# A change to a kernel

A Trainium2 kernel in raw Bass. Each change is traced through the code before it is run; then its result is given, and at the end why.

## The inputs

The reference program's inputs, by name, type and shape:

~~~text
L0_attn_x: float32 [16, 1024, 512]
L0_attn_Wq: float32 [512, 512]
L0_attn_bq: float32 [512]
L0_attn_Wk: float32 [512, 512]
L0_attn_bk: float32 [512]
L0_attn_Wv: float32 [512, 512]
L0_attn_bv: float32 [512]
L0_attn_Wo: float32 [512, 512]
L0_attn_bo: float32 [512]
L0_ffn_gate_w: float32 [8, 512]
L0_ffn_w1: float32 [8, 512, 512]
L0_ffn_b1: float32 [8, 512]
L0_ffn_w2: float32 [8, 512, 512]
L0_ffn_b2: float32 [8, 512]
~~~

## The kernel

This version passes the check below. Parts that the changes do not touch are left out, as marked.

~~~python
from contextlib import ExitStack
import numpy as np
import concourse.bass as bass
import concourse.mybir as mybir
F32 = mybir.dt.float32
F32R = mybir.dt.float32r
I32 = mybir.dt.int32
ALU = mybir.AluOpType
ACT = mybir.ActivationFunctionType
AXX = mybir.AxisListType.X
P = 128
# ... lines 12 to 17 stand in the diff
E = 8
EH = E // 2
DH = D // 2
HW = DH + EH
# ... lines 22 to 24 left out
CREDIT = 2
NBANK = 6
# ... lines 27 to 32 left out
HEADS_OF_PASSES = [(g, j) for a in range(2) for h in range(2) for g in (2 * a, 2 * a + 1) for j in (2 * h, 2 * h + 1)]
NUM_ROWS = [((2 * a + col // 2) * HPG + 2 * h + col % 2) * HD + e for h in range(2) for a in range(2)
            for col in range(HPG) for e in range(HD)]
def scores_of(c):
    return [("S", (c, j)) for j in range(HPG)]
# ... lines 38 to 60 left out
USES = ring_uses()
BANK = {u: n % NBANK for n, u in enumerate(USES)}
# ... lines 63 to 69 left out
def uses_of(parts):
    if parts == ("attn",):
        return ring_uses_alone()
    return [u for u in USES if u[0] != "SKIP" and part_of(*u) in parts]
def per_bank(parts):
# ... lines 75 to 82 stand in the diff
        return self.parts == ("attn",)
    def bank(self, u):
        return BANK_ALONE[u] if self.alone() else BANK[u]
    def lin(self, k, off, c=0):
        return self.i * (2 * k) + (k * off + c)
    def before(self, k):
        return self.base[k] if isinstance(self.i, int) else self.i * (2 * per_bank(ALL)[k]) + self.base[k]
    def use(self, u):
        k = self.bank(u)
        rank = sum(self.bank(v) == k for v in uses_of(self.parts)[:uses_of(self.parts).index(u)])
        n = self.base[k] + rank
        return n if isinstance(self.i, int) else self.i * (2 * per_bank(ALL)[k]) + n
    def claimed(self, u):
        return self.use(u) + CREDIT
    def freed(self, u):
        return self.use(u) + (1 + CREDIT)
    def filled(self, u):
        return self.use(u) + 1
def banks_of(*kinds):
    return sorted({BANK[u] for u in USES if u[0] in kinds})
class Sem:
    def __init__(self, handle, credit=0):
        self.handle, self.credit = handle, credit
    def at(self, n):
        n = n + self.credit
        assert not isinstance(n, int) or n > 0, "a wait that holds from the start"
        return n
CHOOSE_STEPS, SHIFTED, Z_LINKS = 19, 2, 6
def attention(nc, ctx, io, n_blocks, keepers, capacity):
    z_all, ident, ones, keep, any_kept = (keepers[n] for n in ("z_all", "ident", "ones", "keep", "any_kept"))
    x_t = io["x"].rearrange("(n p) d -> n p d", p=P)
# ... lines 114 to 120 stand in the diff
    def ps(name, shape):
        return ctx.enter_context(nc.psum_tensor(name, shape, F32))[:]
    def sem(name, credit=0):
        return Sem(ctx.enter_context(nc.semaphore(name)), credit)
# ... lines 125 to 133 left out
    q_div = sb("q_div", [P, 2, KD, BT])
    k_t = sb("k_t", [P, 2, KD, BT])
    k_sum = sb("k_sum", [P, KD, BT])
    k_carry = sb("k_carry", [P, KD])
    e_tmp = sb("e_tmp", [P, 2, BT])
# ... lines 139 to 145 stand in the diff
    res = sb("res", [P, 2, D])
    den = sb("den", [P, BT // 2])
# ... lines 148 to 154 stand in the diff
    head_cols = sb("head_cols", [P, 2, HD])
    spread = sb("spread", [P, 2, P], F32R)
    bias = sb("bias", [P, 2, KD])
# ... lines 158 to 176 left out
    count = sb("count", [P, 6, E])
    top_prob = sb("top_prob", [P, 8 * TPB])
    z_a = sb("z_a", [P, TPB, E])
    z_b = sb("z_b", [P, TPB, E])
    neg_half = sb("neg_half", [P, TPB])
# ... lines 182 to 188 stand in the diff
        return ap.to_broadcast([ap.shape[0], ap.shape[1], n])
    def repeat(ap, n):
        return ap.unsqueeze(1).to_broadcast([ap.shape[0], n, ap.shape[1]])
    stages = {"wk_t": k_t[:, 0], "wq_t": q_raw, "wv_t": v_tok, "wo_t": k_t[:, 1], "wo": q_div[:, 0]}
    split_of = {"wk_t": w_k, "wq_t": w_q, "wv_t": w_v, "wo_t": w_o}
    BY_COLUMNS = ("wk_t", "wq_t")
    SPLITS = [(name, g) for g in range(KD) for name in BY_COLUMNS] + [("wv_t", None), ("wo_t", None)]
    LOADS = SPLITS[:-2] + [("wo", None)] + SPLITS[-2:]
    w_load = {(name, g): sem(f"load_{name}{'' if g is None else g}") for name, g in LOADS}
    ready = {name: sem(f"ready_{name}") for name in split_of}
    col_load, row_load, ident_set, const_set = (sem("col_load"), sem("row_load"), sem("ident_set"),
# ... lines 200 to 206 stand in the diff
    gate_columns = {"wv_t": lambda ap: ap[:, :, :, DH:HW],
                    "wo_t": lambda ap: ap.rearrange("p k h w -> p (k h) w")[:, :, DH:HW]}
    def weights(name, g):
        stage, w = stages[name], split_of[name]
        if name in BY_COLUMNS:
            cols = slice(g * P, (g + 1) * P)
# ... lines 213 to 228 left out
    def split_high(act, name, g=None):
        act.wait_ge(w_load[name, g].handle, 16)
        stage, parts = weights(name, g)
        act.activation(parts[0], stage, ACT.Copy).then_inc(high_split.handle, 1)
    def split_low(dve, name, g=None):
        dve.wait_ge(high_split.handle, SPLITS.index((name, g)) + 1)
        stage, parts = weights(name, g)
# ... lines 236 to 249 left out
    def set_from_constants(dve):
        dve.wait_ge(const_set.handle, CONSTS)
        rows = row_of_group.rearrange("p (s h j) -> p s h j", s=2, h=2)
# ... lines 253 to 264 left out
        dve.tensor_copy(g_sum, num_ps[:, 1, 0:E]).then_inc(ready["wo_t"].handle, 1)
        dve.tensor_copy(g_bo, num_ps[:, 1, E:2 * E]).then_inc(ready["wo_t"].handle, 1)
# ... lines 267 to 274 left out
    def sum_columns(pe):
        pe.wait_ge(bias_set.handle, BIASES)
        pe.wait_ge(const_set.handle, CONSTS)
        for f in range(KD):
            mm = pe.matmul(num_ps[:, 1, 0:2 * E], ones, gates[:, f, :], start=f == 0, stop=f == KD - 1)
        mm.then_inc(gate_sums.handle, 1)
# ... lines 281 to 284 left out
        pool.affine_select(out=ident, in_=ident, compare_op=ALU.not_equal, fill=1.0, base=0,
                           pattern=[[-1, P]], channel_multiplier=1).then_inc(ident_set.handle, 1)
    def set_constants(pool):
        n = [2]
        def link(ins):
            ins.then_inc(const_set.handle, 1)
# ... lines 291 to 299 stand in the diff
        link(pool.affine_select(out=head_of_row, in_=head_of_row, compare_op=ALU.is_ge, fill=0.0, base=HD - 1,
                                pattern=[[HD, HPG]], channel_multiplier=-1))
        link(pool.memset(head_cols, 0.0))
# ... lines 303 to 308 left out
        for g in range(KD):
            link(pool.affine_select(out=row_of_group, in_=row_of_group, compare_op=ALU.not_equal, fill=1.0,
                                    base=-g * HD, pattern=[[-1, 2 * 2 * HPG]], channel_multiplier=1))
# ... lines 312 to 314 left out
    full = [sem(f"ring_full{k}") for k in range(NBANK)]
    free = [sem(f"ring_free{k}", CREDIT) for k in range(NBANK)]
    x_load = [sem(f"x_load{c}") for c in range(TPB)]
    xf_load, rows_out, rows_load = sem("xf_load"), sem("rows_out"), sem("rows_load")
    res_load = [sem(f"res_load{n}") for n in range(2)]
    stored = [sem(f"stored{n}", 16) for n in range(2)]
    x_stat, x_aggr, x_var, x_rstd, x_centred, x_normed = (sem("x_stat"), sem("x_aggr"), sem("x_var"),
                                                          sem("x_rstd"), sem("x_centred"), sem("x_normed"))
# ... lines 323 to 329 stand in the diff
    o_hi, o_lo, res_bias = sem("o_hi"), sem("o_lo", CREDIT), sem("res_bias")
    x1_stat, x1_aggr = sem("x1_stat", CREDIT), sem("x1_aggr")
    gx_link, gx_done, z_link, z_done = sem("gx_link"), sem("gx_done", CREDIT), sem("z_link"), sem("z_done", CREDIT)
    waited = {e.engine: sem(f"waited_{n}") for n, e in enumerate((nc.sync, nc.vector, nc.gpsimd))}
# ... lines 334 to 336 left out
    base_m1 = [int(k < TPB) for k in range(NBANK)]
    base_0 = [a + b for a, b in zip(base_m1, per_bank(("proj", "turn")))]
    def base_at(t):
        return [a + b * t for a, b in zip(base_0, per_bank(ALL))]
# ... lines 341 to 363 stand in the diff
    z_rstd, z_last = sem("z_rstd"), sem("z_last")
    scratch = (den, rden_high.bitcast(F32))
    PARTS = [(0, 8), (8, 16), (16, 24), (24, n_blocks - 3), (n_blocks - 3, n_blocks - 1), (n_blocks - 1, n_blocks)]
    def part_begun(t):
        return [m for m, (a, b) in enumerate(PARTS[:4]) if b == t]
# ... lines 369 to 374 left out
    def _(sp):
# ... lines 376 to 390 left out
        def spread_moments(st):
# ... lines 392 to 397 left out
            rows = moments_dram[a % 2].rearrange("(o p) c s -> o (p c s)", o=1).to_broadcast([P, P * TPB * 2])
            sp.dma_start(x_rows.rearrange("q p c s -> q (p c s)"), rows).then_inc(rows_load.handle, 16)
        def send_keys(b, c):
            if (b, c) not in KEY_TILES:
                return
            n = KEY_TILES.index((b, c))
            sp.wait_ge(keys_turned.handle, n + 1)
            if n > 1:
                sp.wait_ge(keys_in[n % 2].handle, 16 * HPG * (n // 2))
            sp.dma_start(keys_dram[n % 2], k_turned).then_inc(keys_out.handle, 16)
        def fetch_keys(b, c):
            if (b, c) not in KEY_TILES:
                return
            n = KEY_TILES.index((b, c))
# ... lines 412 to 418 stand in the diff
                             ).then_inc(keys_in[n % 2].handle, 16)
        def load_res(st, off, c):
            if not (off == 0 and c < 2 and isinstance(st.i, int)):
                sp.wait_ge(stored[c % 2].handle, stored[c % 2].at(st.lin(TPB // 2 * 16, off, c // 2 * 16)))
                sp.sem_inc(waited[sp.engine].handle, 1)
                sp.wait_ge(x1_stat.handle, x1_stat.at(st.lin(TPB, off, c - 1)))
# ... lines 425 to 427 left out
        def store(st, c):
            u = ("O", (c, 1))
            sp.wait_ge(free[st.bank(u)].handle, st.freed(u))
# ... lines 431 to 433 left out
        def body(st):
# ... lines 435 to 447 left out
            for c in range(TPB):
                last = c == TPB - 1
                nxt = (t + 1, 0) if last else (t, c + 1)
                if c == 0 and not st.alone():
# ... lines 452 to 455 left out
                    if st.has("turn"):
                        load_features(st)
                if c == 1 and not st.alone():
                    send_keys(t, 2)
                if not st.has("proj") and c:
# ... lines 461 to 472 stand in the diff
                    send_keys(t + 1, 0)
                    fetch_keys(t + 1, 0)
                if last and t == n_blocks - 2:
                    send_keys(t + 1, 1)
                    fetch_keys(t + 1, 1)
# ... lines 478 to 483 left out
        for s in stored:
            sp.wait_ge(s.handle, s.at(n_blocks * TPB // 2 * 16))
            sp.sem_inc(waited[sp.engine].handle, 1)
    @block.tensor
    def _(pe):
        def turn_first(c):
            pe.wait_ge(free[c].handle, free[c].at(0))
            pe.wait_ge(x_normed.handle, x_normed.at(c + 1))
            for k in range(KD):
                mm = pe.transpose(ring[:, c, k * P:(k + 1) * P], x_tok[:, c, k * P:(k + 1) * P], ident)
            mm.then_inc(full[c].handle, 1)
        def project(st, kind, g):
# ... lines 496 to 500 left out
            for k in range(KD):
                for a, b in ((0, 0), (0, 1), (1, 0)):
                    mm = pe.matmul(bank, w[a][:, k, g * P:(g + 1) * P], xt[b][:, k, :],
# ... lines 504 to 506 left out
        def two_halves(st, kind, c, rows, w):
            for h in range(2):
# ... lines 509 to 515 left out
                for k, a, b in terms:
                    if st.alone() and a == 1 and n == 2 * KD:
                        pe.wait_ge(o_lo.handle, o_lo.at(st.lin(TPB, st.off, c + 1)))
                    mm = pe.matmul(bank[:, 0:HW], rows[a](k), w[b][:, k, h, :],
# ... lines 520 to 522 left out
        def chunks(st, c, *places):
            for kind, j in chunks_of(c, *places):
                name = f"w{kind.lower()}_t"
                if name in BY_COLUMNS and not st.has("attn"):
                    pe.wait_ge(ready[name].handle, j + 1)
                elif j == 0 and not st.has("attn"):
                    pe.wait_ge(ready[name].handle, READY[name])
                if kind != "V":
                    project(st, kind, j)
                else:
                    two_halves(st, "V", j, [lambda k, h=h: xt[h][:, k, j * P:(j + 1) * P] for h in range(2)], w_v)
        def denominators(st):
# ... lines 535 to 537 left out
            pe.wait_ge(prod.handle, prod.at(st.lin(KD, st.off + 1, KD)))
            for g in range(KD):
                for s in range(2):
                    mm = pe.matmul(bank[g * HD:(g + 1) * HD, 0:BT // 2], head_cols[:, s],
                                   k_sum[:, g, s * BT // 2:(s + 1) * BT // 2], start=s == 0, stop=s == 1,
                                   tile_position=(0, g * HD))
            mm.then_inc(full[st.bank(u)].handle, 1)
        def spread_reciprocals(st):
            pe.wait_ge(rden_parts.handle, rden_parts.at(st.lin(1, st.off + 1, 1)))
            for g in range(KD):
                pe.wait_ge(free[BANK[("R", g)]].handle, st.claimed(("R", g)))
            for s in range(2):
                for g in range(KD):
                    k, rows = BANK[("R", g)], slice(g * HD, (g + 1) * HD)
                    mm = pe.matmul(ring[:, k, s * BT // 2:(s + 1) * BT // 2], spread[rows, s], rden[rows],
                                   start=True, stop=True, skip_group_check=True, tile_position=(g * HD, 0))
# ... lines 554 to 605 stand in the diff
                for c in range(TPB):
                    turn_first(c)
                return
            for c in range(TPB):
                last = c == TPB - 1
                if proj:
                    if c == 0 and not attn:
                        for k in range(TPB):
# ... lines 614 to 629 stand in the diff
                    sum_columns(pe)
                if c == 2 and proj:
                    denominators(st)
                if not last and attn:
                    scores(st, st.off, c + 1)
                if last and proj:
                    scores(st, st.off + 1, 0)
                if proj:
                    chunks(st, c, 2, 3)
# ... lines 639 to 649 stand in the diff
        run(pe, body)
        for m in range(len(PARTS)):
            pe.wait_ge(chosen.handle, chosen.at((m + 1) * CHOOSE_STEPS - 1))
            mm = pe.matmul(ring[:, 0, 0:E], ones, count[:, m], start=m == 0, stop=m == len(PARTS) - 1)
        mm.then_inc(counted.handle, 1)
    @block.scalar
    def _(act):
        def relu_exp(st, kind, g):
            u, m = (kind, g), kind == "K"
            act.wait_ge(full[st.bank(u)].handle, st.filled(u))
            bank = ring[:, st.bank(u)]
            if g:
                act.wait_ge(free[BANK[(kind, g - 1)]].handle, st.freed((kind, g - 1)))
            else:
                for k in banks_of(kind):
                    act.wait_ge(free[k].handle, free[k].at(st.before(k)))
# ... lines 666 to 669 left out
        def split_first_high(c):
            act.wait_ge(full[c].handle, full[c].at(1))
            act.activation(xt[0][:, :, c * P:(c + 1) * P], ring[:, c].rearrange("p (k t) -> p k t", k=KD),
                           ACT.Copy).then_inc(xt_hi.handle, 1)
        def split_x_high(st, c):
            act.wait_ge(full[BANK[("V", (c, 1))]].handle, st.filled(("V", (c, 1))))
# ... lines 676 to 684 stand in the diff
        def chunks(st, c, *places):
            for kind, j in chunks_of(c, *places):
                if kind != "V":
                    relu_exp(st, kind, j)
        def body(st):
            attn, proj, turns = (st.has(p) for p in ALL)
            if not attn and not proj:
                for c in range(TPB):
                    split_first_high(c)
# ... lines 694 to 699 stand in the diff
                if last and turns:
                    split_x_high(st, 0)
                    split_x_high(st, 1)
# ... lines 703 to 713 stand in the diff
                    act.wait_ge(full[st.bank(u)].handle, st.filled(u))
                    for m in part_begun(st.off - 1):
                        act.wait_ge(chosen.handle, (m + 1) * CHOOSE_STEPS)
# ... lines 717 to 723 stand in the diff
                if proj:
                    chunks(st, c, 2, 3)
                if last and turns:
# ... lines 727 to 730 left out
        def split_first():
            for name, g in SPLITS[1:2 * KD]:
                split_high(act, name, g)
            act.wait_ge(bias_set.handle, BIASES)
        load_biases(act)
        split_high(act, "wk_t", 0)
        run(act, body, split_first)
        exponential(act, 5)
    @block.vector
    def _(dve):
# ... lines 741 to 747 stand in the diff
            dve.wait_ge(full[st.bank(u)].handle, st.filled(u))
            bank = ring[:, st.bank(u)]
            dve.wait_ge(phi_exp.handle, phi_exp.at(st.lin(2 * KD, st.off + 1, phi_index(kind, g) + 1)))
            par = (st.off + 1) % 2
            out = k_t[:, par, g] if m else q_raw[:, g]
            dve.scalar_tensor_tensor(out, bank, bias[:, m, g:g + 1], e_tmp[:, m], ALU.add, ALU.max).then_inc(free[st.bank(u)].handle, 1)
        def key_sums(st, g):
            par = (st.off + 1) % 2
            out = k_t[:, par, g]
            n = st.lin(KD, st.off + 1, g + 1)
            dve.wait_ge(free[BANK[("K", g)]].handle, st.freed(("K", g)))
            start = 0.0 if par == 0 else k_carry[:, g:g + 1]
            dve.tensor_tensor_scan(k_sum[:, g], out, out, start, ALU.add, ALU.max).then_inc(k_scan.handle, 1)
# ... lines 761 to 770 left out
        def chunks(st, c, *places):
            for kind, j in chunks_of(c, *places):
                if kind == "V":
                    values(st, j)
                else:
                    phi(st, kind, j)
                if kind == "K":
                    key_sums(st, j)
        def turn_keys(b, c):
            if (b, c) not in KEY_TILES:
                return
            n = KEY_TILES.index((b, c))
            if n:
                dve.wait_ge(keys_out.handle, 16 * n)
            dve.transpose(k_turned.rearrange("p j (g b) -> p g j b", g=KD),
                          k_t[:, b % 2, :, c * P:(c + 1) * P].rearrange("p g (j a) -> p g j a", j=HPG)
                          ).then_inc(keys_turned.handle, 1)
# ... lines 788 to 798 left out
        def split_first_low(c):
            dve.wait_ge(xt_hi.handle, xt_hi.at(c + 1))
            t = slice(c * P, (c + 1) * P)
            dve.tensor_tensor(xt[1][:, :, t], ring[:, c].rearrange("p (k t) -> p k t", k=KD),
                              xt[0].bitcast(F32)[:, :, t], ALU.subtract).then_inc(free[c].handle, 1)
# ... lines 804 to 808 left out
        def moments(st, tiles):
            a = st.off + 2
            for c in tiles:
                dve.wait_ge(x_load[c].handle, x_load[c].at(st.lin(16, a, 16)))
                dve.bn_stats(stats[:, c], x_tok[:, c]).then_inc(x_stat.handle, 1)
            if tiles[0] == 0:
                dve.wait_ge(gx_done.handle, gx_done.at(st.lin(1, a - 1)))
            for c in tiles:
# ... lines 817 to 827 stand in the diff
        def residual(st, c):
            if c == 0:
                dve.wait_ge(z_done.handle, z_done.at(st.lin(1, st.off)))
            dve.wait_ge(res_bias.handle, res_bias.at(st.lin(TPB, st.off, c + 1)))
            for h in range(2):
                u = ("O", (c, h))
                dve.wait_ge(full[st.bank(u)].handle, st.filled(u))
                bank = ring[:, st.bank(u)]
                cols = slice(h * DH, (h + 1) * DH)
                dve.tensor_tensor(res[:, c % 2, cols], bank[:, 0:DH], res[:, c % 2, cols], ALU.add)
                dve.tensor_tensor(gate_o[:, c, h * EH:(h + 1) * EH], bank[:, DH:HW],
                                             g_bo[:, h * EH:(h + 1) * EH], ALU.add).then_inc(free[st.bank(u)].handle, 1)
        def residual_moments(st, c):
            dve.wait_ge(free[st.bank(("O", (c, 1)))].handle, st.freed(("O", (c, 1))))
            dve.bn_stats(stats1[:, c], res[:, c % 2]).then_inc(x1_stat.handle, 1)
            dve.wait_ge(x1_stat.handle, x1_stat.at(st.lin(TPB, st.off, c + 1)))
# ... lines 844 to 928 left out
        def body(st):
# ... lines 930 to 938 left out
            for c in range(TPB):
                last = c == TPB - 1
# ... lines 941 to 943 left out
                if c < 2 and attn and proj:
                    turn_keys(st.off, c + 1)
                if last and proj:
                    divide(st)
# ... lines 948 to 960 stand in the diff
                if c == 2 and proj:
# ... lines 962 to 977 stand in the diff
                    turn_keys(st.off + 1, 1)
                if c == 2 and proj:
                    dve.wait_ge(rden_hi.handle, rden_hi.at(st.lin(1, st.off + 1, 1)))
                    dve.scalar_tensor_tensor(rden, rden_high.bitcast(F32), lo_rows, den,
                                             ALU.mult, ALU.add).then_inc(rden_parts.handle, 1)
# ... lines 983 to 989 left out
                if proj:
                    chunks(st, c, 2, 3)
                if last and turns:
                    split_x_low(st, 3)
                if last and not attn:
                    split_low(dve, "wo_t")
# ... lines 996 to 1003 stand in the diff
                    for m in part_begun(st.off - 1):
                        choose(m, range(6, 13))
                if last and proj:
# ... lines 1007 to 1027 left out
    def _(pool):
# ... lines 1029 to 1048 left out
        def linked(s, st, off, per):
            n = [0]
            def link(ins):
                n[0] += 1
                ins.then_inc(s.handle, 1)
                pool.wait_ge(s.handle, s.at(st.lin(per, off, n[0])))
            return link
        def gate_in(st):
            b = (st.off + 1) % 2
            link = linked(gx_link, st, st.off + 1, 3)
# ... lines 1059 to 1070 left out
        def logits(st):
            b = st.off % 2
            link = linked(z_link, st, st.off, Z_LINKS)
# ... lines 1074 to 1090 left out
        def chunks(st, c, *places):
            for use in chunks_of(c, *places):
                if use in PRODUCTS:
                    products(st, use[1])
        def body(st):
# ... lines 1096 to 1099 left out
            for c in range(TPB):
                last = c == TPB - 1
# ... lines 1102 to 1125 left out
def experts(nc, io, n_blocks, keepers):
    wts, keep, any_kept, moments, ident = (keepers[n] for n in ("z_all", "keep", "any_kept", "moments", "ident"))
    out_b = io["out"].rearrange("(n c p) d -> n p c d", c=TPB, p=P)
    with ExitStack() as ctx:
        def sb(name, shape, dt=F32):
            return ctx.enter_context(nc.sbuf_tensor(name, shape, dt))[:]
        def sem(name, credit=0):
            return Sem(ctx.enter_context(nc.semaphore(name)), credit)
# ... lines 1134 to 1144 left out
        pt = ctx.enter_context(nc.psum_tensor("e_pt", [P, TPB, 512], F32))[:]
        ph = ctx.enter_context(nc.psum_tensor("e_ph", [P, 2, 512], F32))[:]
        py = ctx.enter_context(nc.psum_tensor("e_py", [P, 2, 512], F32))[:]
# ... lines 1148 to 1168 left out
        def _(sp):
            def body(i):
                sp.wait_ge(out_store.handle, out_store.at(i * 16))
                sp.sem_inc(passed[sp.engine].handle, 1)
                sp.dma_start(acc, out_b[i, :, :, :]).then_inc(x1_load.handle, 16)
                def load(n, uses, e, idx):
                    sp.wait_ge(y_added.handle, y_added.at((idx - 1) * TPB))
                    sp.sem_inc(passed[sp.engine].handle, 1)
                    for dst, src in ((w1[:, n], io["w1_t"]), (w2[:, n], io["w2_t"])):
                        sp.dma_start(dst, src[e, :, :].rearrange("(k p) d -> p k d", p=P)
                                     ).then_inc(w_load[n].handle, 16)
                    with nc.allow_non_contiguous_dma("a column of biases"):
                        sp.dma_start(b1[:, n], io["b1"][e, :].rearrange("(k p) -> p k", p=P)
                                     ).then_inc(w_load[n].handle, 16)
                    sp.dma_start(b2[:, n], io["b2"][bass.ds(e, 1), :].to_broadcast([P, D])
                                 ).then_inc(w_load[n].handle, 16)
                over_experts(sp, i, load)
                sp.wait_ge(y_added.handle, y_added.at((i + 1) * (E * TPB)))
                sp.sem_inc(passed[sp.engine].handle, 1)
                sp.dma_start(out_b[i, :, :, :], acc).then_inc(out_store.handle, 16)
# ... lines 1189 to 1194 left out
        def _(dve):
            def body(i):
                tiles = bass.ds(i * TPB, TPB)
                dve.wait_ge(x1_load.handle, x1_load.at((i + 1) * 16))
                dve.sem_inc(passed[dve.engine].handle, 1)
                dve.tensor_copy(mom, moments[:, tiles, :]).then_inc(copied.handle, 1)
                dve.tensor_tensor(wt, wts[:, tiles, :], keep.unsqueeze(1).to_broadcast([P, TPB, E]),
                                               ALU.mult).then_inc(copied.handle, 1)
                dve.wait_ge(copied.handle, copied.at((i + 1) * 2))
                dve.sem_inc(passed[dve.engine].handle, 1)
                for c in range(TPB):
                    dve.tensor_scalar(norm[:, c], acc[:, c], mom[:, c, 0:1], mom[:, c, 1:2],
                                                   ALU.subtract, ALU.mult).then_inc(normed.handle, 1)
                def add(n, uses, e, idx):
                    for c in range(TPB):
                        m = idx * TPB + c
                        dve.wait_ge(y_full.handle, y_full.at(m + 1))
                        dve.sem_inc(passed[dve.engine].handle, 1)
                        dve.wait_ge(y_added.handle, y_added.at(m))
                        dve.sem_inc(passed[dve.engine].handle, 1)
                        dve.tensor_tensor(y_b, py[:, c % 2], b2[:, n], ALU.add).then_inc(y_bias.handle, 1)
                        dve.wait_ge(y_bias.handle, y_bias.at(m + 1))
                        dve.sem_inc(passed[dve.engine].handle, 1)
                        dve.scalar_tensor_tensor(acc[:, c], y_b, wt[:, c, bass.ds(e, 1)], acc[:, c],
                                                               ALU.mult, ALU.add).then_inc(y_added.handle, 1)
                over_experts(dve, i, add)
# ... lines 1221 to 1223 left out
        def _(pe):
            def body(i):
                for c in range(TPB):
# ... lines 1227 to 1229 left out
                    for k in range(KD):
                        mm = pe.transpose(pt[:, c, k * P:(k + 1) * P], norm[:, c, k * P:(k + 1) * P], ident)
                    mm.then_inc(turned.handle, 1)
                def expert(n, uses, e, idx):
                    for g in range(KD):
# ... lines 1235 to 1238 left out
                        for k in range(KD):
                            mm = pe.matmul(ph[:, g % 2], w1[:, n, k, g * P:(g + 1) * P], xt[:, k],
# ... lines 1241 to 1253 left out
            def body(i):
                for c in range(TPB):
                    act.wait_ge(turned.handle, turned.at(i * TPB + c + 1))
                    act.activation(xt[:, :, c * P:(c + 1) * P],
                                                    pt[:, c].rearrange("p (k t) -> p k t", k=KD), ACT.Copy).then_inc(turned_out.handle, 1)
                def hidden(n, uses, e, idx):
                    for g in range(KD):
                        act.wait_ge(h_full.handle, h_full.at(idx * KD + g + 1))
                        act.activation(hid[:, g], ph[:, g % 2], ACT.Silu, bias=b1[:, n, g:g + 1]).then_inc(h_out.handle, 1)
                over_experts(act, i, hidden)
# ... lines 1264 to 1268 left out
        def sb(name, shape, dt=F32):
            return keep.enter_context(nc.sbuf_tensor(name, shape, dt))[:]
# ... lines 1271 to 1297 left out
~~~

## The check

Each version is built for the chip and then run in the instruction-level simulator with its race detector on. The run must end, and the outputs must be finite and agree with the reference within bounds. A version can fail by a data race, a semaphore race, a deadlock, NaN or inf, wrong values, a read of memory that it has not written, or a refusal by the build. The simulator fills memory that was never written with NaN and refuses most reads of bytes that still belong to an earlier tile.

## Change 1, to the kernel above

~~~diff
--- before.py
+++ after.py
@@ -12,6 +12,7 @@
 HEADS, HD = 16, 32
 D = HEADS * HD
 KD = D // P
+HT = P // 2
 HPG = P // HD
 TPB = 4
 BT = TPB * P
@@ -75,8 +76,8 @@
     return [sum(BANK[u] == k for u in uses_of(parts)) for k in range(NBANK)]
 ALL = ("attn", "proj", "turn")
 class Step:
-    def __init__(self, i, off, parts, base):
-        self.i, self.off, self.parts, self.base = i, off, parts, base
+    def __init__(self, i, off, parts, base, prev=None):
+        self.i, self.off, self.parts, self.base, self.prev = i, off, parts, base, prev
     def has(self, part):
         return part in self.parts
     def alone(self):
@@ -114,7 +115,7 @@
     x_feat = io["x_t"].rearrange("(k p) t -> p k t", p=P)
     moments_dram = nc.dram_tensor("moments_rows", (2, P, TPB, 2), F32, kind="Internal").ap()
     keys_dram = nc.dram_tensor("keys_turned", (2, P, TPB, P), F32, kind="Internal").ap()
-    KEY_TILES = [(b, c) for b in range(n_blocks) for c in range(TPB) if b % 2 == 0 or c < TPB - 1]
+    KEY_TILES = [(b, c) for b in range(n_blocks) for c in range(TPB)]
     out_t = io["out"].rearrange("(n p) d -> n p d", p=P)
     def sb(name, shape, dt=F32):
         return ctx.enter_context(nc.sbuf_tensor(name, shape, dt))[:]
@@ -139,7 +140,7 @@
     v_tok = sb("v_tok", [P, TPB, D])
     k_turned = sb("k_turned", [P, HPG, P])
     k_tok = sb("k_tok", [P, 2, HPG, KD, HD])
-    s_mask = sb("s_mask", [P, HPG, KD, P])
+    s_mask = sb("s_mask", [P, HPG, KD, HT])
     kv_diag = sb("kv_diag", [P, KD, P])
     kv_sum = sb("kv_sum", [P, KD, HD])
     o_t = [sb(f"o_{h}", [P, KD, P], F32R) for h in ("hi", "lo")]
@@ -148,7 +149,8 @@
     rden_high = sb("rden_high", [P, BT // 2], F32R)
     rden = sb("rden", [P, BT // 2], F32R)
     lo_rows = sb("lo_rows", [P, 1])
-    causal = sb("causal", [P, P])
+    causal = sb("causal", [P, HT])
+    apart_kept = sb("apart_kept", [P, 2, P])
     head_of_row = sb("head_of_row", [P, HPG])
     row_of_group = sb("row_of_group", [P, 2 * 2 * HPG])
     lo_half = sb("lo_half", [P, 2])
@@ -182,7 +184,8 @@
     ring = ps("ring", [P, NBANK, 512])
     num_ps = ps("num_ps", [P, 2, 512])
     num = num_ps[:, :, 0:2 * P]
-    kv_ps = num_ps[:, 0, 2 * P:2 * P + KD * HD]
+    kv_ps = [num_ps[:, n, 2 * P:2 * P + KD * HD] for n in range(2)]
+    apart = num_ps[:, :, 3 * P:4 * P]
     o_wide = [o.rearrange("p (h g) t -> p h (g t)", h=2) for o in o_t]
     def over(ap, n):
         ap = ap if len(ap.shape) == 3 else ap.unsqueeze(2)
@@ -200,7 +203,7 @@
                                                 sem("const_set"))
     bias_set, high_split, gate_sums, gate_split = (sem("bias_set"), sem("high_split"), sem("gate_sums"),
                                                    sem("gate_split"))
-    COLS, ROWS, BIASES, CONSTS = 4 * 16, 2 * 16, 3, 19 + E
+    COLS, ROWS, BIASES, CONSTS = 4 * 16, 2 * 16, 3, 21 + E
     READY = {"wv_t": 2, "wo_t": 4}
     def halves(ap):
         return ap.rearrange("p k h w -> p (k h) w")[:, :, 0:DH]
@@ -291,9 +294,13 @@
             n[0] += 1
             pool.wait_ge(const_set.handle, n[0])
         link(pool.memset(ones, 1.0))
-        link(pool.memset(causal, 1.0))
-        link(pool.affine_select(out=causal, in_=causal, compare_op=ALU.is_ge, fill=0.0, base=0,
+        square = s_mask.rearrange("p j g t -> p (j g t)")[:, 0:P]
+        link(pool.memset(square, 1.0))
+        link(pool.affine_select(out=square, in_=square, compare_op=ALU.is_ge, fill=0.0, base=0,
                                 pattern=[[1, P]], channel_multiplier=-1))
+        for s in range(2):
+            half = slice(s * HT, (s + 1) * HT)
+            link(pool.tensor_copy(causal[half], square[half, half]))
         link(pool.memset(head_of_row, 1.0))
         link(pool.affine_select(out=head_of_row, in_=head_of_row, compare_op=ALU.is_ge, fill=0.0, base=0,
                                 pattern=[[-HD, HPG]], channel_multiplier=1))
@@ -323,7 +330,7 @@
     xt_hi, xt_lo, phi_relu, phi_exp = sem("xt_hi"), sem("xt_lo"), sem("phi_relu"), sem("phi_exp")
     k_scan, k_carried, prod = sem("k_scan"), sem("k_carried"), sem("prod")
     den_rec, rden_hi, rden_parts = sem("den_rec"), sem("rden_hi"), sem("rden_parts")
-    summed = sem("summed")
+    kv_added, summed, moved, joined = sem("kv_added"), sem("summed"), sem("moved"), sem("joined")
     keys_turned, keys_out = sem("keys_turned"), sem("keys_out")
     keys_in = [sem(f"keys_in{n}") for n in range(2)]
     kv_summed, kv_kept = sem("kv_summed"), sem("kv_kept")
@@ -341,23 +348,32 @@
     def run(eng, body, after_first=lambda: None):
         body(Step(0, -2, ("turn",), [0] * NBANK))
         after_first()
-        body(Step(0, -1, ("proj", "turn"), base_m1))
+        st = Step(0, -1, ("proj", "turn"), base_m1)
+        body(st)
         for t in range(n_blocks - 2):
-            body(Step(0, t, ALL, base_at(t)))
+            st = Step(0, t, ALL, base_at(t), st)
+            body(st)
         t = n_blocks - 2
-        body(Step(0, t, ("attn", "proj"), base_at(t)))
-        body(Step(0, t + 1, ("attn",), [a + b for a, b in zip(base_at(t), per_bank(("attn", "proj")))]))
-    def kv_before(st, c, each=1):
-        par = st.off % 2
-        per = 2 * TPB - 1
-        return st.i * (per * each) + (st.off // 2 * per + TPB * par + c) * each
-    def first_tile(st, c):
-        return st.off % 2 == 0 and c == 0
-    def last_tile(st, c):
-        return st.off % 2 == 1 and c == TPB - 1
-    def num_at(g, j):
+        st = Step(0, t, ("attn", "proj"), base_at(t), st)
+        body(st)
+        body(Step(0, t + 1, ("attn",), [a + b for a, b in zip(base_at(t), per_bank(("attn", "proj")))], st))
+    def kv_before(off, c, s):
+        return off // 2 * (4 * TPB - 1) + 2 * (TPB * (off % 2) + c) + s
+    def first_of_pair(off, c, s):
+        return off % 2 == 0 and c == 0 and s == 0
+    def last_of_pair(off, c, s):
+        return off % 2 == 1 and c == TPB - 1 and s == 1
+    def tile_after(off, c):
+        return (off, c + 1) if c < TPB - 1 else (off + 1, 0)
+    def starts_late(off, c):
+        return off == 0 and c == 0
+    def num_at(g, j, s):
         rows = (2 * (g % 2) + j % 2) * HD
-        return num_ps[rows:rows + HD, j // 2, g // 2 * P:(g // 2 + 1) * P], rows
+        first = g // 2 * P + s * HT
+        return num_ps[rows:rows + HD, j // 2, first:first + HT], rows
+    def apart_at(g, j, s):
+        rows = (2 * (g % 2) + j % 2) * HD
+        return apart[rows:rows + HD, s, g // 2 * HT:(g // 2 + 1) * HT], rows
     def phi_index(kind, g):
         return PHIS.index((kind, g))
     chosen, exp_done, counted = sem("chosen"), sem("exp_done"), sem("counted")
@@ -412,7 +428,7 @@
             sp.wait_ge(keys_out.handle, 16 * (n + 1))
             if n > 1:
                 before, tile = KEY_TILES[n - 2]
-                sp.wait_ge(summed.handle, TPB * before + tile + 1)
+                sp.wait_ge(summed.handle, 2 * (TPB * before + tile + 1))
             heads = keys_dram[n % 2].rearrange("(i a) j x -> j a i x", i=HPG)
             for j in range(HPG):
                 sp.dma_start(k_tok[j * HD:(j + 1) * HD, n % 2].rearrange("a i g b -> a i (g b)"), heads[j]
@@ -461,12 +477,12 @@
                     store(st, c - 1)
                 if not last or st.has("proj"):
                     load_res(st, *nxt)
-                if c == 0 and st.alone():
-                    send_keys(t, 2)
-                    fetch_keys(t, 2)
+                if c < 2 and st.alone():
+                    send_keys(t, c + 2)
+                    fetch_keys(t, c + 2)
                 if c == 1 and not st.alone():
                     fetch_keys(t, 2)
-                if c == 2:
+                if c == 2 and st.has("proj"):
                     send_keys(t, 3)
                     fetch_keys(t, 3)
                 if last and st.has("proj"):
@@ -554,52 +570,79 @@
                     if s == 1:
                         mm.then_inc(full[k].handle, 1)
         def scores(st, off, c):
-            par, t = off % 2, slice(c * P, (c + 1) * P)
+            par = off % 2
             for u in scores_of(c):
                 pe.wait_ge(free[st.bank(u)].handle, st.claimed(u))
             for g in range(KD):
                 if c == 0:
                     pe.wait_ge(free[BANK[("R", g)]].handle, st.freed(("R", g)))
-                for j, u in enumerate(scores_of(c)):
-                    rows = slice(j * HD, (j + 1) * HD)
-                    mm = pe.matmul(ring[:, st.bank(u), g * P:(g + 1) * P], k_t[rows, par, g, t], q_div[rows, par, g, t],
-                                   start=True, stop=True, skip_group_check=True, tile_position=(j * HD, 0))
-                    if g == KD - 1:
-                        mm.then_inc(full[st.bank(u)].handle, 1)
-        def from_state(st, c):
-            pe.wait_ge(o_lo.handle, o_lo.at(st.lin(TPB, st.off, c)))
-            if first_tile(st, c):
+                for s in range(2):
+                    t = slice(c * P + s * HT, c * P + (s + 1) * HT)
+                    for j, u in enumerate(scores_of(c)):
+                        rows = slice(j * HD, (j + 1) * HD)
+                        mm = pe.matmul(ring[s * HT:(s + 1) * HT, st.bank(u), g * HT:(g + 1) * HT],
+                                       k_t[rows, par, g, t], q_div[rows, par, g, t], start=True, stop=True,
+                                       skip_group_check=True, tile_position=(j * HD, s * HT))
+                        if g == KD - 1 and s == 1:
+                            mm.then_inc(full[st.bank(u)].handle, 1)
+        def from_state(off, c, s):
+            n = kv_before(off, c, s)
+            if first_of_pair(off, c, s):
                 return
-            pe.wait_ge(kv_kept.handle, kv_kept.at(kv_before(st, c, HPG)))
+            pe.wait_ge(kv_kept.handle, kv_kept.at(HPG * n))
+            begins = (0, 1) if s == 0 else (1,) if first_of_pair(off, c, 0) else ()
             for g, j in HEADS_OF_PASSES:
-                rows = slice(j // 2 * 2 * HD, (j // 2 + 1) * 2 * HD)
-                out, col = num_at(g, j)
-                pe.matmul(out, kv_diag[rows, g, j * HD:(j + 1) * HD],
-                          q_div[rows, st.off % 2, g, c * P:(c + 1) * P],
-                          start=g < 2, stop=False, skip_group_check=True, tile_position=(j // 2 * 2 * HD, col))
+                r = j // 2
+                rows, t = slice(r * HT, (r + 1) * HT), slice(c * P + s * HT, c * P + (s + 1) * HT)
+                out, col = num_at(g, j, s)
+                pe.matmul(out, kv_diag[rows, g, j * HD:(j + 1) * HD], q_div[rows, off % 2, g, t],
+                          start=r in begins and g < 2, stop=r != s, skip_group_check=True, tile_position=(r * HT, col))
+        def add_state(off, c, s):
+            if last_of_pair(off, c, s):
+                return
+            n = KEY_TILES.index((off, c))
+            pe.wait_ge(keys_in[n % 2].handle, 16 * HPG * (n // 2 + 1))
+            rows = slice(s * HT, (s + 1) * HT)
+            for g in range(KD):
+                for j in range(HPG):
+                    cols = slice((g * HPG + j) * HD, (g * HPG + j + 1) * HD)
+                    mm = pe.matmul(kv_ps[s][j * HD:(j + 1) * HD, g * HD:(g + 1) * HD], k_tok[rows, n % 2, j, g],
+                                   v_tok[rows, c, cols], start=first_of_pair(off, c, s) and g == 0, stop=True,
+                                   skip_group_check=True, tile_position=(s * HT, j * HD))
+            if s == 0:
+                mm.then_inc(kv_added.handle, 1)
         def from_tile(st, c):
             for u in scores_of(c):
                 if c:
                     pe.wait_ge(free[st.bank(u)].handle, st.freed(u))
                 else:
                     pe.wait_ge(free[BANK[u]].handle, st.before(BANK[u]) + CREDIT)
-            for g, j in HEADS_OF_PASSES:
-                head = (g * HPG + j) * HD
-                out, col = num_at(g, j)
-                mm = pe.matmul(out, v_tok[:, c, head:head + HD], s_mask[:, j, g], start=first_tile(st, c) and g < 2,
-                               stop=g >= 2, skip_group_check=True, tile_position=(0, col))
-            mm.then_inc(summed.handle, 1)
-        def add_state(st, c):
-            if last_tile(st, c):
-                return
-            n = KEY_TILES.index((st.off, c))
-            pe.wait_ge(keys_in[n % 2].handle, 16 * HPG * (n // 2 + 1))
-            for g in range(KD):
-                for j in range(HPG):
-                    cols = slice((g * HPG + j) * HD, (g * HPG + j + 1) * HD)
-                    pe.matmul(kv_ps[j * HD:(j + 1) * HD, g * HD:(g + 1) * HD], k_tok[:, n % 2, j, g], v_tok[:, c, cols],
-                                   start=first_tile(st, c) and g == 0, stop=g == KD - 1, skip_group_check=True,
-                                   tile_position=(0, j * HD))
+            for four in range(0, HEADS, HPG):
+                for s in range(2):
+                    rows = slice(s * HT, (s + 1) * HT)
+                    for g, j in HEADS_OF_PASSES[four:four + HPG]:
+                        head = (g * HPG + j) * HD
+                        out, col = num_at(g, j, s) if j // 2 == s else apart_at(g, j, s)
+                        mm = pe.matmul(out, v_tok[rows, c, head:head + HD], s_mask[rows, j, g], start=False, stop=True,
+                                       skip_group_check=True, tile_position=(s * HT, col))
+                    if four == HEADS - HPG:
+                        mm.then_inc(summed.handle, 1)
+        def early_half(st, off, c):
+            pe.wait_ge(o_lo.handle, o_lo.at(TPB * off + c))
+            if c == 0:
+                before = st if off > st.off else st.prev
+                for h in range(2):
+                    u = ("V", (0, h))
+                    pe.wait_ge(free[BANK[u]].handle, before.freed(u))
+            from_state(off, c, 0)
+            add_state(off, c, 0)
+        def late_half(st, c):
+            if c == 0:
+                for k in banks_of("V"):
+                    pe.wait_ge(free[k].handle, free[k].at(st.before(k)))
+            from_state(st.off, c, 1)
+            add_state(st.off, c, 1)
+            from_tile(st, c)
         def body(st):
             attn, proj, turns = (st.has(p) for p in ALL)
             if not attn and not proj:
@@ -614,16 +657,13 @@
                             pe.wait_ge(free[k].handle, free[k].at(1))
                     elif c == 0:
                         pe.wait_ge(xt_lo.handle, xt_lo.at(TPB * (st.off + 1)))
-                    chunks(st, c, 0, 1)
+                    chunks(st, c, 0)
+                    if attn and starts_late(st.off, c):
+                        pe.wait_ge(ready["wo_t"].handle, READY["wo_t"])
+                        early_half(st, st.off, c)
+                    chunks(st, c, 1)
                 if attn:
-                    if c == 0 and st.off == 0:
-                        pe.wait_ge(ready["wo_t"].handle, READY["wo_t"])
-                    if c == 0:
-                        for k in banks_of("V"):
-                            pe.wait_ge(free[k].handle, free[k].at(st.before(k)))
-                    from_state(st, c)
-                    add_state(st, c)
-                    from_tile(st, c)
+                    late_half(st, c)
                 if c == 1 and not attn:
                     sum_gates(pe, (0, 1))
                 if c == 2 and not attn:
@@ -639,11 +679,15 @@
                 if c == 1 and not attn:
                     sum_gates(pe, (2, 3))
                 if attn:
+                    if st.alone() and not last:
+                        early_half(st, st.off, c + 1)
                     if st.alone():
                         pe.wait_ge(o_hi.handle, o_hi.at(st.lin(TPB, st.off, c + 1)))
                     else:
                         pe.wait_ge(o_lo.handle, o_lo.at(st.lin(TPB, st.off, c + 1)))
                     two_halves(st, "O", c, [lambda k, h=h: o_t[h][:, k, :] for h in range(2)], w_o)
+                    if not st.alone():
+                        early_half(st, *tile_after(st.off, c))
                 if c == 2 and proj:
                     spread_reciprocals(st)
         pe.wait_ge(ident_set.handle, 1)
@@ -676,9 +720,9 @@
             act.wait_ge(x_normed.handle, x_normed.at(TPB * (st.off + 2) + c + 1))
             t = slice(c * P, (c + 1) * P)
             act.activation(xt[0][:, :, t], x_in[:, :, t], ACT.Copy).then_inc(xt_hi.handle, 1)
-        def keep_state(st, c):
-            if not last_tile(st, c):
-                act.wait_ge(kv_summed.handle, kv_summed.at(kv_before(st, c) + 1))
+        def keep_state(off, c, s):
+            if not last_of_pair(off, c, s):
+                act.wait_ge(kv_summed.handle, kv_summed.at(kv_before(off, c, s) + 1))
                 for j in range(HPG):
                     rows = slice(j * HD, (j + 1) * HD)
                     act.activation(kv_diag[rows, :, rows], kv_sum[rows], ACT.Copy).then_inc(kv_kept.handle, 1)
@@ -694,6 +738,8 @@
                 return
             for c in range(TPB):
                 last = c == TPB - 1
+                if attn and not starts_late(st.off, c):
+                    keep_state(st.off, c, 0)
                 if c == 0 and proj:
                     for m in part_begun(st.off - 1):
                         exponential(act, m)
@@ -703,11 +749,16 @@
                 if c == 1 and not attn:
                     split_high(act, "wv_t")
                 if proj:
-                    chunks(st, c, 0, 1)
+                    chunks(st, c, 0)
+                    if attn and starts_late(st.off, c):
+                        keep_state(st.off, c, 0)
+                    chunks(st, c, 1)
                 if c == 1 and st.alone():
                     exponential(act, 4)
                 if attn:
-                    act.wait_ge(summed.handle, summed.at(st.lin(TPB, st.off, c + 1)))
+                    act.wait_ge(summed.handle, summed.at(2 * st.lin(TPB, st.off, c + 1)))
+                    act.activation(apart_kept, apart, ACT.Copy).then_inc(moved.handle, 1)
+                    act.wait_ge(joined.handle, joined.at(st.lin(TPB, st.off, c + 1)))
                     act.activation(o_wide[0], num, ACT.Copy).then_inc(o_hi.handle, 1)
                 if c == 2 and proj:
                     u = ("DEN", 0)
@@ -717,7 +768,7 @@
                     act.activation(den, ring[:, st.bank(u), 0:BT // 2], ACT.Copy,
                                    bias=DEN_EPS).then_inc(free[st.bank(u)].handle, 1)
                 if attn:
-                    keep_state(st, c)
+                    keep_state(st.off, c, 1)
                 if c == 2 and proj:
                     act.wait_ge(den_rec.handle, den_rec.at(st.lin(1, st.off + 1, 1)))
                     act.activation(rden_high, den, ACT.Copy).then_inc(rden_hi.handle, 1)
@@ -741,7 +792,7 @@
         def mask_scores(st, c):
             for j, u in enumerate(scores_of(c)):
                 dve.wait_ge(full[st.bank(u)].handle, st.filled(u))
-                dve.tensor_tensor(s_mask[:, j], ring[:, st.bank(u)].rearrange("p (g t) -> p g t", g=KD),
+                dve.tensor_tensor(s_mask[:, j], ring[:, st.bank(u), 0:KD * HT].rearrange("p (g t) -> p g t", g=KD),
                                   repeat(causal, KD), ALU.mult).then_inc(free[st.bank(u)].handle, 1)
         def phi(st, kind, g):
             u, m = (kind, g), kind == "K"
@@ -817,11 +868,20 @@
                 dve.wait_ge(x_stat.handle, x_stat.at(st.lin(TPB, a, c + 1)))
                 dve.sem_inc(waited[dve.engine].handle, 1)
                 dve.bn_aggr(mv0[:, a % 2, c], stats[:, c]).then_inc(x_aggr.handle, 1)
-        def sum_state(st, c):
-            if last_tile(st, c):
+        def join_halves(st, c):
+            dve.wait_ge(moved.handle, moved.at(st.lin(TPB, st.off, c + 1)))
+            flat = num_ps.rearrange("p n f -> p (n f)")[:, HT:HT + 2 * (2 * P * 2 - HT)]
+            sums = flat.rearrange("p (n f) -> p n f", n=2)[:, :, 0:2 * P].rearrange(
+                "p n (g t) -> p n g t", t=P)[:, :, :, 0:HT]
+            rest = apart_kept.rearrange("p n (g t) -> p n g t", t=HT)[:, ::-1]
+            dve.tensor_tensor(sums, sums, rest, ALU.add).then_inc(joined.handle, 1)
+        def sum_state(off, c, s):
+            if last_of_pair(off, c, s):
                 return
-            new = kv_ps.rearrange("p (g e) -> p g e", g=KD)
-            if first_tile(st, c):
+            if s == 0:
+                dve.wait_ge(kv_added.handle, kv_added.at(TPB * off + c + 1))
+            new = kv_ps[s].rearrange("p (g e) -> p g e", g=KD)
+            if first_of_pair(off, c, s):
                 dve.tensor_copy(kv_sum, new).then_inc(kv_summed.handle, 1)
             else:
                 dve.tensor_tensor(kv_sum, new, kv_sum, ALU.add).then_inc(kv_summed.handle, 1)
@@ -948,13 +1008,16 @@
                 if last and attn and proj:
                     residual_moments(st, 2)
                 if proj:
-                    chunks(st, c, 0, 1)
+                    chunks(st, c, 0)
+                    if attn and starts_late(st.off, c):
+                        sum_state(st.off, c, 0)
+                    chunks(st, c, 1)
                 if c == 0 and not attn:
                     moments(st, range(TPB))
                 if last and turns:
                     split_x_low(st, 0)
                     split_x_low(st, 1)
-                if c == 2 and attn:
+                if c == 2 and attn and proj:
                     turn_keys(st.off, 3)
                 if last and proj:
                     turn_keys(st.off + 1, 0)
@@ -962,16 +1025,18 @@
                     for m in part_begun(st.off - 1):
                         choose(m, range(17, CHOOSE_STEPS))
                 if attn:
+                    dve.wait_ge(summed.handle, summed.at(2 * st.lin(TPB, st.off, c + 1)))
+                    sum_state(st.off, c, 1)
+                    join_halves(st, c)
                     dve.wait_ge(o_hi.handle, o_hi.at(st.lin(TPB, st.off, c + 1)))
                     dve.tensor_tensor(o_wide[1], num, o_wide[0].bitcast(F32), ALU.subtract).then_inc(o_lo.handle, 1)
-                    sum_state(st, c)
                 if c == 2 and proj:
                     dve.wait_ge(free[BANK[("DEN", 0)]].handle, st.freed(("DEN", 0)))
                     dve.reciprocal(den, den).then_inc(den_rec.handle, 1)
                 if not last and attn:
                     mask_scores(st, c + 1)
-                if c == 0 and st.alone():
-                    turn_keys(st.off, 2)
+                if c < 2 and st.alone():
+                    turn_keys(st.off, c + 2)
                 if last and proj:
                     mask_scores(st, 0)
                 if last and st.off == n_blocks - 2:
@@ -996,8 +1061,12 @@
                     set_gates(dve)
                 if st.alone() and last:
                     choose(4, range(13, 17))
+                if st.alone() and not last:
+                    sum_state(st.off, c + 1, 0)
                 if attn:
                     residual(st, c)
+                    if proj:
+                        sum_state(*tile_after(st.off, c), 0)
                     if c != 2 or not proj:
                         residual_moments(st, c)
                 if c == 0 and proj:
~~~

### Trace

1. Hunks in order.
 - `HT = 64`. `Step` gains `prev`. `KEY_TILES` covers every tile.
 - `s_mask` shrinks to 64 queries per head, `causal` becomes [P, 64], and `apart_kept` [P, 2, 128] is new.
 - `kv_ps` becomes two views, columns 256:384 of each `num_ps` bank. `apart` is columns 384:512 of both banks.
 - `CONSTS` goes from 19+E to 21+E. `causal` is built from a square held in `s_mask`.
 - Semaphores `kv_added`, `moved` and `joined` are new, and `summed` counts two per tile.
 - `run` passes `prev`. `kv_before`, `first_of_pair`, `last_of_pair`, `num_at` and `apart_at` work per half.
 - SP changes when keys are sent and fetched.
 - PE: `scores`, `from_state`, `add_state` and `from_tile` are per half, the last three placed in `early_half` and `late_half`.
 - ACT: `keep_state` runs per half, and a copy of `apart` precedes `o_hi`.
 - DVE: `join_halves` is new, `sum_state` runs per half, and `turn_keys` moves.

2. Constants. The causal part had two links (memset, select) and now has four (memset, select, two copies), so 19 becomes 21. `square` is 128 of the 1024 floats per partition in `s_mask`. `causal[half] = square[half, half]` keeps each partition in place, and each link waits for the previous one. This closes.

3. Scores. For s=0 and s=1, `ring[s*64:(s+1)*64, bank, g*64:(g+1)*64]` fills all 128 partitions and columns 0:256. `mask_scores` reads exactly those. The row tiles j go to the separate banks of the S uses. The cross block (keys of half 0, queries of half 1) has to come through the state, which `from_state(off, c, 1)` supplies after `add_state(off, c, 0)`. This is consistent.

4. Key tiles. n = 4b+c. The fetch of n waits for `summed` ≥ 2·(tile n-2, plus 1), and `from_tile` increments once for s=0 and once for s=1 at `four == 12`. In the last block, SP sends tiles 2 and 3 at c=0 and c=1, and DVE turns them at the same c. PE needs tile 3 at the end of c=2. The `load_res` before the fetch at c=1 needs the statistic of tile 0, which DVE reaches after `sum_state(…,1,0)`, fed by keys already fetched. No cycle appears in the printed lines.

5. State counts. `kv_before(0,0,1)` = 1, so PE waits for `kv_kept` 4, which is `keep_state(0,0,0)`. A middle value, (1,1,0), gives 2·(4+1) = 10. The last of a pair, (1,3,1), gives 15, and that half adds no state. (2,0,1) gives 15+1 = 16. `kv_added` at (off,c) is 4·off+c+1, one per s=0 half. All match.

6. Could `kv_sum` or `kv_diag` be overwritten while read? `sum_state(c,1)` waits for `summed`, which follows PE's wait on the kept s=0 state. `sum_state(c+1,0)` waits for `kv_added`, which follows the `kv_kept` wait. At the first half of a pair there is no `kv_kept` wait, but `from_state(off-1,3,1)` already waited for the last kept state. Ordered.

7. Row tiles against banks. `from_state` uses row tile r = j//2 into bank j//2. `add_state` and `from_tile` use row tile s into bank s. Row tile and bank therefore always agree, which keeps TensorE writes from different row tiles out of one bank at the same time, as the Trainium skill (PSUM page) requires.

8. After `summed`, ACT reads `apart` in both banks while DVE `sum_state(c,1)` reads `kv_ps[1]` in bank 1. Does anything order them? DVE waits only on `summed`, and `moved` comes later. The Trainium skill (PSUM page) counts two readers of one bank and quadrant as a collision on the chip. No bytes are shared and neither writes, so it remains a possible report by the checker rather than a value fault.

9. `join_halves` addresses. `flat` starts at 64 and has length 2·448 = 896, ending at 960 of 1024. Row n=0 starts at 64 (bank 0, column 64) and n=1 at 512 (bank 1, column 0). The sums are thus bank 0 columns 64:128 and 192:256 (s=1), and bank 1 columns 0:64 and 128:192 (s=0). `rest` reversed pairs n=0 with apart bank 1 (s=1, j<2) and n=1 with apart bank 0 (s=0, j≥2). The mapping is right. It adds in place, so both num targets must already hold the state's share.

10. Who writes those targets in an ordinary tile? `from_state(off,c,0)` writes columns s=0 in both banks, and `from_state(off,c,1)` writes columns s=1 in both. Its starts for (g<2, j) clear each bank × quadrant once, so later writes without start overwrite where the bits are still clear and add where a matmul has set them. An ordinary tile is sound.

11. The first tile of a pair, (0,0). `from_state(0,0,0)` meets `if first_of_pair(off, c, s): return` and writes nothing. `add_state` with start at g=0 clears the bits of bank 0 and writes columns 256:384. `from_state(0,0,1)` has `begins = (1,)` and writes only columns 64:128 and 192:256 of both banks. `from_tile` with s=0 and j=0,1 writes `num` bank 0, s=0 columns. With s=0 and j=2,3 it takes `apart_at` and writes bank 0 columns 384:512. With s=1, j=2,3 goes to bank 1, s=1 columns, and j=0,1 goes to apart bank 1.

12. So who writes bank 1, columns 0:64 and 128:192, for tile (0,0)? No matmul of this tile. The start on bank 1 clears only bits; the Trainium skill (PSUM page) says the data stays. `join_halves` has no case for the first tile: it reads these columns, adds `apart_kept[:, 0]` and writes them back. Then `o_wide[0]` and `o_wide[1]` take them into the output projection.

13. What do they hold? The printed startup use of that bank is `num_ps[:, 1, 0:2 * E]`, columns 0:16. The bodies of the other startup gate work are left out. With only the printed writers, columns 16:64 and 128:192 are unwritten, hence NaN. At (2,0) the same columns hold the numerator of tile (1,3), finite but unwanted, so the fault recurs even if startup happened to fill them.

14. Early placement. `early_half` waits for `o_lo` of the previous tile, which follows DVE's join and `sum_state`; the V banks are awaited through `st.prev` or `st`. Nothing there clears the stale columns.

15. Weighing. The missing state share for heads j=2,3 in the first half of every even block is certain on every schedule. The two-reader overlap of step 8 is only possible. Unwritten PSUM entering an add at the first attention tile should surface. Finite wrong values would follow only if unseen startup lines fill the columns. The forecast is failure by NaN.

Verdict before the run: it produces NaN or inf (chance of passing: 8 in 100).

### Result

The version failed with a data race.

~~~text
PsumBankConflict: PSUM bank conflict (core 0): Activation READ(num_ps) and the earlier DVE READ(num_ps) both use PSUM bank 7, partitions 0-31, and nothing orders them: the earlier instruction is DVE instruction #100 and engine Activation is only synchronized with DVE instructions through #98.
Prior Instruction I-35349 : DVE TensorTensor wait:S[summed]>=2 out=[dt.float32@kv_sum_set:[[128, 128], [1, 128]]] in=[dt.float32@num_ps_set+768:[[1024, 128], [1, 128]], dt.float32@kv_sum_set:[[128, 128], [1, 128]]] op=AluOpType.add  update:S[kv_summed]++1
Current Instruction I-31638 : ACT Activation wait:S[summed]>=2 out=[dt.float32@apart_kept_set:[[256, 128], [1, 256]]] in=[dt.float32@num_ps_set+384:[[1024, 128], [512, 2], [1, 128]], 0, 1, 0] func=ActivationFunctionType.Copy  update:S[moved]++1
~~~

## Trying a fix

Step 8: DVE #100 reads `num_ps` from 768, `kv_ps[1]`; the ACT copy of `apart` starts at 384 and spans both banks. Activation knows DVE through #98. `sum_state` needs the `moved` wait first; placed after `join_halves`, it would meet `o_hi`. Step 12's stale first-tile columns are mended too.

~~~diff
--- before.py
+++ after.py
@@ -870,10 +870,13 @@
                 dve.bn_aggr(mv0[:, a % 2, c], stats[:, c]).then_inc(x_aggr.handle, 1)
         def join_halves(st, c):
-            dve.wait_ge(moved.handle, moved.at(st.lin(TPB, st.off, c + 1)))
             flat = num_ps.rearrange("p n f -> p (n f)")[:, HT:HT + 2 * (2 * P * 2 - HT)]
             sums = flat.rearrange("p (n f) -> p n f", n=2)[:, :, 0:2 * P].rearrange(
                 "p n (g t) -> p n g t", t=P)[:, :, :, 0:HT]
-            rest = apart_kept.rearrange("p n (g t) -> p n g t", t=HT)[:, ::-1]
-            dve.tensor_tensor(sums, sums, rest, ALU.add).then_inc(joined.handle, 1)
+            kept = apart_kept.rearrange("p n (g t) -> p n g t", t=HT)
+            if first_of_pair(st.off, c, 0):
+                dve.tensor_tensor(sums[:, 0], sums[:, 0], kept[:, 1], ALU.add)
+                dve.tensor_copy(sums[:, 1], kept[:, 0]).then_inc(joined.handle, 1)
+            else:
+                dve.tensor_tensor(sums, sums, kept[:, ::-1], ALU.add).then_inc(joined.handle, 1)
         def sum_state(off, c, s):
             if last_of_pair(off, c, s):
@@ -1027,4 +1030,5 @@
                 if attn:
                     dve.wait_ge(summed.handle, summed.at(2 * st.lin(TPB, st.off, c + 1)))
+                    dve.wait_ge(moved.handle, moved.at(st.lin(TPB, st.off, c + 1)))
                     sum_state(st.off, c, 1)
                     join_halves(st, c)
~~~

ACT's copy now ends before `sum_state` reads bank 7, and ACT's next read waits for `joined`, a later DVE instruction. No cycle arises: `moved` needs only `summed` and earlier ACT work. For the first tile of a pair the bank 7 columns are copied, not added to, so nothing stale enters, and `joined` still counts one per tile. The risk is a later fault that the early stop hid, in the left-out lines or the last block. Chance of passing: 77 in 100.

The patched version passed the check.

The run confirms the two hunks together, in the simulator; the patched version was not run on a chip. The patch cures the fault by ordering the two reads. It gives up the overlap of `sum_state` with ACT's copy and keeps `sum_state` ahead of the join. By the printed code the place after the `o_lo` subtraction would also be ordered. The first-tile branch was not tested alone, so the run does not prove its need.

## Why change 1 failed

The deciding rule is in the Trainium skill (PSUM page): two engines may not access one bank and quadrant unordered, reads against reads included. Before change 1, `sum_state` stood after the wait on `o_hi` and the subtraction, so ACT's read of `num` was complete. The page measured `PSUM_COLLISION` and wrong data for overlapping ScalarE and VectorE reads, even at disjoint columns; a run on a chip would meet this when the two reads overlap in time.

The trace in hindsight. Step 8 found the exact pair, then discounted it: "it remains a possible report by the checker rather than a value fault". It took disjoint bytes and two reads as harmless to values, against the page it cited, which says colliding reads return wrong data. Step 15 then called the overlap "only possible". The printed code shows the same `summed` threshold on both engines and no wait between the reads, so the missing order is certain. Both reads also come before `join_halves`, where the fault of steps 11 to 13 would first act.

That second fault is real in the code: for tile (0,0) no matmul of the tile writes the first-half columns of bank 1. The patched version copies `kept[:, 0]` there instead of adding to what the columns hold. Step 15 places it in "the first half of every even block", which is too wide: `first_of_pair` holds only for the first half of the first tile of such a block. No run reached that fault by itself, so the NaN forecast for it stays untested.

To carry over. When a change adds or moves an access to a PSUM bank, look for the wait that orders it against each access by another engine to the same bank and quadrant, read against read included and even when the bytes are disjoint. Two engines released by the same semaphore value get no order from it. Where two faults stand in the code, forecast the one that the run reaches first.
